# A change to a kernel

A Trainium2 kernel in Tile for eight cores. Each change is traced through the code before it is run; then its result is given, and at the end why.

## The inputs

From the reference program:

~~~python
kernel_name = 'mk_recurrent_d2_jaxref_r8_0ba7a1'
~~~

The reference program's inputs, by name, type and shape, before any split over the cores:

~~~text
L0_attn_x: bfloat16 [4, 256, 512]
L0_attn_wq: bfloat16 [512, 512]
L0_attn_wk: bfloat16 [512, 512]
L0_attn_wv: bfloat16 [512, 512]
L0_attn_wo: bfloat16 [512, 512]
L0_ffn_gate_w: bfloat16 [8, 512]
L0_ffn_gate_b: bfloat16 [8]
L0_ffn_expert_w: bfloat16 [8, 512, 512]
L0_ffn_expert_b: bfloat16 [8, 512]
L1_attn_w_qkv: bfloat16 [768, 512]
L1_attn_b_qkv: bfloat16 [768]
L1_attn_w_dense: bfloat16 [512, 512]
L1_attn_b_dense: bfloat16 [512]
L1_ffn_router_w: bfloat16 [4, 512]
L1_ffn_A: bfloat16 [4, 16, 512]
L1_ffn_B: bfloat16 [4, 512, 16]
~~~

## The kernel

This version passes the check below.

~~~python
import numpy as np
import ml_dtypes
import concourse.bass as bass
from concourse import mybir
from concourse.libnrt import (
    PhysicalAddress,
    get_dma_mask_from_physical,
    logical_to_physical_core_id,
)
F32 = mybir.dt.float32
BF = mybir.dt.bfloat16
H = mybir.dt.float16
U32 = mybir.dt.uint32
ALU = mybir.AluOpType
ACTF = mybir.ActivationFunctionType
AX = mybir.AxisListType
NEG = -1.0e30
EPS = 1e-5
def input_shard_spec():
    return {
        "L0_attn_x": (("core_a", "core_b"), None, None),
        "L0_attn_wq": ("hbm", None),
        "L0_attn_wk": ("hbm", None),
        "L0_attn_wv": ("hbm", None),
        "L1_attn_w_qkv": ("hbm", None),
        "L1_attn_b_qkv": ("hbm",),
    }
def _tables():
    p = np.arange(128)
    th = np.arange(256).astype(np.float32)
    inv = (1.0 / np.float32(1e6) ** (np.arange(0, 16, 2, dtype=np.float32) / np.float32(16))).astype(np.float32)
    fr = (th[:, None] * inv[None, :]).astype(np.float32)
    emb = np.concatenate([fr, fr], -1)
    c1, s1 = np.cos(emb), np.sin(emb)
    s1 = np.concatenate([-s1[:, :8], s1[:, 8:]], -1)
    c0, s0 = np.cos(th), np.sin(th)
    tab = np.zeros((128, 80), np.float32)
    for b in range(2):
        r = p + 128 * b
        tab[:, 3 * b], tab[:, 3 * b + 1], tab[:, 3 * b + 2] = c0[r], s0[r], -s0[r]
        tab[:, 16 + 16 * b : 32 + 16 * b] = c1[r]
        tab[:, 48 + 16 * b : 64 + 16 * b] = s1[r]
    cst = np.zeros((128, 520 + 1024), np.float32)
    cst[:, 0:128] = np.eye(128)
    cst[:, 256:384] = np.where(p[None, :] > p[:, None], NEG, 0)
    cst[:, 384:512] = np.where(p[:, None] > p[None, :], NEG, 0)
    cst[:, 512:520] = np.arange(8)[None, :]
    for i in range(4):
        src = 32 * ((p // 32 + i) % 4) + p % 32
        cst[:, 520 + 128 * i : 648 + 128 * i] = cst[src, 256:384]
        cst[:, 1032 + 128 * i : 1160 + 128 * i] = cst[src, 384:512]
    return tab, cst.astype(ml_dtypes.bfloat16)
def _pair_target(arm):
    me = arm.logical
    rank = me % 8
    dst = me - rank + (rank ^ 1)
    ps, pd = _phys(arm, me), _phys(arm, dst)
    return PhysicalAddress.from_phys(pd), get_dma_mask_from_physical(ps, pd)
def _phys(arm, logical):
    return logical_to_physical_core_id(logical, arm.node_id_4, trn_type="TRN2")
def _to_zero(arm, rank):
    me = arm.logical - arm.logical % 8 + rank
    ps, pd = _phys(arm, me), _phys(arm, arm.logical - arm.logical % 8)
    return PhysicalAddress.from_phys(pd), get_dma_mask_from_physical(ps, pd)
def kernel(tc, ins, outs):
    nc = tc.nc
    v, s, g, te, sy = nc.vector, nc.scalar, nc.gpsimd, nc.tensor, nc.sync
    tab_np, cst_np = _tables()
    tab_d = nc.inline_tensor(tab_np, name="tab_d")
    cst_d = nc.inline_tensor(cst_np, name="cst_d")
    idh_d = nc.inline_tensor(np.eye(128, dtype=np.float16), name="idh_d")
    x = ins["L0_attn_x"]
    out = outs[0]
    groups = [list(range(8))]
    ENG = mybir.EngineType
    with (
        tc.sbuf_pool(name="one", bufs=1) as one,
        tc.sbuf_pool(name="wk", bufs=2) as wk,
        tc.psum_pool(name="psA", bufs=7) as psA,
        tc.psum_pool(name="psB", bufs=1) as psB,
    ):
        xt = [one.tile([128, 512], BF, name=f"x{b}") for b in range(2)]
        sy.dma_start(out=xt[0][:], in_=x[0, 0:128, :])
        s.dma_start(out=xt[1][:], in_=x[0, 128:256, :])
        half = s.partition_id() % 2
        xo_ = one.tile([128, 512], BF, name="xown")
        s.dma_start(out=xo_[:], in_=x[0, bass.ds(half * 128, 128), :])
        cst = one.tile([128, 1544], BF, name="cst")
        idh = one.tile([128, 128], H, name="idh")
        sy.dma_start(out=idh[:], in_=idh_d[:, :])
        warm = one.tile([128, 1], F32, name="warm")
        g.memset(warm[:], 0.0)
        s.activation(warm[:], warm[:], ACTF.Tanh)
        tab = one.tile([128, 80], F32, name="tab")
        s.dma_start(out=tab[:], in_=tab_d[:, :])
        s.dma_start(out=cst[:], in_=cst_d[:, :])
        def wT(name, src, rows):
            t = one.tile([128, 4, rows], BF, name=name)
            sy.dma_start_transpose(out=t[:], in_=src)
            return t
        def wN(name, src):
            n = src.shape[0] // 128
            t = one.tile([128, n, 512], BF, name=name)
            sy.dma_start(out=t[:], in_=src.rearrange("(o p) c -> p o c", p=128))
            return t
        gw = one.tile([12, 512], BF, name="gw")
        gb = one.tile([128, 8], BF, name="gb")
        eb = one.tile([8, 512], BF, name="eb")
        bq = one.tile([1, 384], BF, name="bq")
        bd = one.tile([1, 512], BF, name="bd")
        bn = one.tile([128, 4, 4, 16], BF, name="bn")
        s.dma_start(out=gw[0:8, :], in_=ins["L0_ffn_gate_w"][:, :])
        s.dma_start(out=gw[8:12, :], in_=ins["L1_ffn_router_w"][:, :])
        s.dma_start(out=gb[:], in_=ins["L0_ffn_gate_b"][:].unsqueeze(0).to_broadcast([128, 8]))
        wkT = wT("wkT", ins["L0_attn_wk"][:, :], 256)
        wqT = wT("wqT", ins["L0_attn_wq"][:, :], 256)
        wvT = wT("wvT", ins["L0_attn_wv"][:, :], 256)
        ewT = []
        for e in range(8):
            ewT.append(wT(f"ewT{e}", ins["L0_ffn_expert_w"][e, :, :], 512))
            if e == 0:
                sy.dma_start(out=eb[:], in_=ins["L0_ffn_expert_b"][:, :])
        woT = wT("woT", ins["L0_attn_wo"][:, :], 512)
        wqkvT = wT("wqkvT", ins["L1_attn_w_qkv"][:, :], 384)
        aT = wT("aT", ins["L1_ffn_A"][:, :, :].flatten_outer_dims(), 64)
        sy.dma_start(out=bq[:], in_=ins["L1_attn_b_qkv"][:].unsqueeze(0))
        wdn = wN("wdn", ins["L1_attn_w_dense"][:, :])
        sy.dma_start(out=bd[:], in_=ins["L1_attn_b_dense"][:].unsqueeze(0))
        for e in range(4):
            sy.dma_start(out=bn[:, :, e, :], in_=ins["L1_ffn_B"][e, :, :].rearrange("(o p) r -> p o r", p=128))
        idb = cst[:, 0:128]
        triS2, triS, triT = cst[:, 128:384], cst[:, 256:384], cst[:, 384:512]
        ms = tc.manual_schedule(engines={ENG.PE, ENG.DVE, ENG.Activation, ENG.Pool})
        ms.__enter__()
        onesb = one.tile([128, 128], BF, name="onesb")
        g.memset(onesb[:], 1.0)
        kpads, qpads = [], []
        for i, val in enumerate((-4.0, -16.0)):
            kp = one.tile([128, 2, 16, 32], H, name=f"kp{i}")
            qp = one.tile([128, 2, 16, 32], H, name=f"qp{i}")
            kpads.append(kp)
            qpads.append(qp)
        ev = [one.tile([128, 7, 256], BF, name=f"ev{i}") for i in range(2)]
        def pads(i):
            g.memset(kpads[i][:], 0.0)
            g.memset(kpads[i][:, :, :, 16:17], (-4.0, -16.0)[i])
            g.memset(qpads[i][:], 0.0)
        pads(0)
        mhalf = one.tile([128, 1], F32, name="mhalf")
        v.memset(mhalf[:], -0.5)
        def rstd(mv, name):
            rs = one.tile([128, 1], F32, name="rs" + name)
            ve = wk.tile([128, 1], F32, name="ve")
            v.tensor_scalar(ve[:], mv[:, 1:2], EPS, None, op0=ALU.add)
            g.tensor_tensor(rs[:], ve[:], mhalf[:], op=ALU.pow)
            return rs
        def layernorm(src, name):
            st = wk.tile([128, 6], F32, name="st")
            mv = one.tile([128, 2], F32, name="mv" + name)
            v.bn_stats(st[:], src)
            v.bn_aggr(mv[:], st[:])
            return mv, rstd(mv, name)
        def normed(src, mv, rs, name):
            xn = one.tile([128, 512], H, name="xn" + name)
            v.tensor_scalar(xn[:], src, mv[:, 0:1], rs[:], op0=ALU.subtract, op1=ALU.mult)
            return xn
        def transpose4(dst, src, copy):
            ps = psA.tile([128, 4, 128], H, name="psa")
            for c in range(4):
                te.transpose(ps[:, c, :], src[:, c * 128 : (c + 1) * 128], idh[:])
            copy(dst, ps[:])
        def vcopy(d, a):
            v.tensor_copy(d, a)
        def scopy(d, a):
            s.activation(d, a, ACTF.Copy)
        xnT = one.tile([128, 4, 2, 128], H, name="xnT")
        mv_a, rs_a = layernorm(xt[0][:], "00")
        st1 = wk.tile([128, 6], F32, name="st")
        v.bn_stats(st1[:], xt[1][:])
        xn_a = normed(xt[0][:], mv_a, rs_a, "00")
        mv_b = one.tile([128, 2], F32, name="mv01")
        v.bn_aggr(mv_b[:], st1[:])
        rs_b = rstd(mv_b, "01")
        transpose4(xnT[:, :, 0, :], xn_a[:], vcopy)
        xn_b = normed(xt[1][:], mv_b, rs_b, "01")
        transpose4(xnT[:, :, 1, :], xn_b[:], vcopy)
        va0 = one.tile([128, 2, 16, 17], H, name="va0")
        g.memset(va0[:, :, :, 16:17], 1.0)
        va1 = one.tile([128, 2, 4, 17], H, name="va1")
        g.memset(va1[:, :, :, 16:17], 1.0)
        iota8 = one.tile([128, 8], F32, name="iota8")
        g.tensor_copy(iota8[:], cst[:, 512:520])
        for t in ev:
            g.memset(t[:], 0.0)
        def proj(w, b):
            ps = psA.tile([128, 256], F32, name="psa")
            for c in range(4):
                te.matmul(ps[:], lhsT=xnT[:, c, b, :], rhs=w[:, c, :], start=c == 0, stop=c == 3)
            return ps
        def rope0(ps, b, pad, between):
            pv = ps[:].rearrange("p (h n t) -> p h n t", n=8, t=2)
            a = wk.tile([128, 16, 8, 2], F32, name="ra")
            s.activation(a[:], pv, ACTF.Copy, scale=tab[:, 3 * b : 3 * b + 1])
            o = pad[:, b, :, 0:16].rearrange("p h (n t) -> p h n t", t=2)
            v.scalar_tensor_tensor(o[:, :, :, 0], pv[:, :, :, 1], tab[:, 3 * b + 2 : 3 * b + 3], a[:, :, :, 0], op0=ALU.mult, op1=ALU.add)
            between()
            v.scalar_tensor_tensor(o[:, :, :, 1], pv[:, :, :, 0], tab[:, 3 * b + 1 : 3 * b + 2], a[:, :, :, 1], op0=ALU.mult, op1=ALU.add)
            between()
        def turn(dst, pad, b, scale, copy):
            ps = psA.tile([128, 4, 128], H, name="psa")
            for c in range(4):
                te.transpose(ps[:, c, :], pad[:, b, 4 * c : 4 * c + 4, :].rearrange("p h r -> p (h r)"), idh[:])
            if copy is s:
                s.activation(dst[:, :, b, :], ps[:], ACTF.Copy, scale=scale)
            else:
                v.tensor_scalar(dst[:, :, b, :], ps[:], scale, None, op0=ALU.mult)
        gT = one.tile([128, 4, 12], BF, name="gT")
        xTo = one.tile([128, 4, 128], BF, name="xTo")
        def top(lg):
            m8 = wk.tile([128, 8], F32, name="m8")
            i8 = wk.tile([128, 8], U32, name="i8")
            f8 = wk.tile([128, 8], F32, name="f8")
            v.max(m8[:], lg)
            yield
            v.max_index(i8[:], m8[:], lg)
            yield
            v.tensor_copy(f8[:], i8[:])
            yield
            tops.append((m8, f8))
        tops = []
        oh = one.tile([128, 8], BF, name="oh")
        psls = []
        def gate_steps():
            st = wk.tile([128, 6], F32, name="st")
            mv0 = one.tile([128, 2], F32, name="mvown")
            v.bn_stats(st[:], xo_[:])
            yield
            v.bn_aggr(mv0[:], st[:])
            yield
            rs0 = rstd(mv0, "own")
            yield
            psl = psls[0]
            t8 = wk.tile([128, 8], F32, name="t8")
            v.tensor_scalar(t8[:], psl[:, 1, :], mv0[:, 0:1], None, op0=ALU.mult)
            yield
            lg = wk.tile([128, 8], F32, name="lg")
            v.tensor_tensor(lg[:], psl[:, 0, :], t8[:], op=ALU.subtract)
            yield
            v.scalar_tensor_tensor(lg[:], lg[:], rs0[:], gb[:], op0=ALU.mult, op1=ALU.add)
            yield
            yield from top(lg[:])
            v.tensor_scalar(oh[:], iota8[:], tops[0][1][:, 0:1], None, op0=ALU.is_equal)
            yield
        gate = gate_steps()
        def gstep():
            next(gate, 0)
        def nop():
            pass
        kT0 = one.tile([128, 4, 2, 128], H, name="kT0")
        qT0 = one.tile([128, 4, 2, 128], H, name="qT0")
        pk0 = proj(wkT, 0)
        rope0(pk0, 0, kpads[0], nop)
        pq0 = proj(wqT, 0)
        rope0(pq0, 0, qpads[0], nop)
        psg = psB.tile([128, 4, 12], BF, name="psb")
        for c in range(4):
            te.transpose(psg[:, c, :], gw[:, c * 128 : (c + 1) * 128], cst[0:12, 0:12])
        scopy(gT[:], psg[:])
        turn(kT0, kpads[0], 0, 1.0, s)
        pk1 = proj(wkT, 1)
        psx = psB.tile([128, 4, 128], BF, name="psb")
        for c in range(4):
            te.transpose(psx[:, c, :], xo_[:, c * 128 : (c + 1) * 128], idb)
        turn(qT0, qpads[0], 0, 0.25, v)
        rope0(pk1, 1, kpads[0], nop)
        scopy(xTo[:], psx[:])
        pq1 = proj(wqT, 1)
        for _ in range(3):
            gstep()
        psl = psB.tile([128, 2, 8], F32, name="psb")
        psls.append(psl)
        for c in range(4):
            te.matmul(psl[:, 1, :], lhsT=onesb[:], rhs=gT[:, c, 0:8], start=c == 0, stop=c == 3)
        for c in range(4):
            te.matmul(psl[:, 0, :], lhsT=xTo[:, c, :], rhs=gT[:, c, 0:8], start=c == 0, stop=c == 3, skip_group_check=True)
        rope0(pq1, 1, qpads[0], gstep)
        def vproj():
            ps = psB.tile([128, 2, 256], F32, name="psb")
            for b in range(2):
                for c in range(4):
                    te.matmul(ps[:, b, :], lhsT=xnT[:, c, b, :], rhs=wvT[:, c, :], start=c == 0, stop=c == 3, skip_group_check=True)
            scopy(va0[:, :, :, 0:16], ps[:].rearrange("p b (h d) -> p b h d", d=16))
        rows = [slice(32 * i, 32 * i + 32) for i in range(4)]
        class attention:
            def __init__(self, name, kT, qT, qpad, scale, va_of):
                self.kT, self.qT, self.qpad, self.scale, self.va = kT, qT, qpad, scale, va_of
                self.ctx = one.tile([128, 2, 256], H, name="ctx" + name)
                self.ctxT = one.tile([128, 2, 2, 128], H, name="ctxT" + name)
                self.qTm = one.tile([128, 4, 2, 128], H, name="qTm" + name)
                self.p0, self.p1 = [None] * 4, {}
            def quad(self, n=4):
                return [psA.tile([128, 2, 2, 128], F32, name="psa") for _ in range(n)]
            def mask(self, ps, tri, part):
                off = 520 if tri is triS else 1032
                for i in range(4):
                    for r in range(4):
                        c = (r + i) % 4
                        d = ps[i][rows[c], :, :, :].rearrange("p a b k -> p (a b) k") if part is None else ps[i][rows[c], :, part, :]
                        t = cst[rows[r], off + 128 * i : off + 128 * i + 128].unsqueeze(1).to_broadcast([32, d.shape[1], 128])
                        te.matmul(d, lhsT=idb[rows[r], 32 * r : 32 * r + 32], rhs=t, start=True, stop=False, skip_group_check=True, tile_position=(32 * r, 32 * c))
            def pre(self):
                self.ps0 = self.quad()
                self.mask(self.ps0, triS, None)
            def s_b0(self, f, mid):
                ps = self.ps0
                for c in range(4):
                    for gg in range(4):
                        te.matmul(ps[gg][:, c // 2, c % 2, :], lhsT=self.qT[rows[gg], c, 0, :], rhs=self.kT[rows[gg], c, 0, :], start=False, stop=True, skip_group_check=True)
                mid()
                qp = self.qpad[:, 0, :, 16].rearrange("p (c g) -> p c g", g=4)
                for gg in range(4):
                    v.tensor_reduce(qp[:, :, gg], ps[gg][:].rearrange("p a b k -> p (a b) k"), axis=AX.X, op=ALU.max)
                    f(0)
            def s_b1(self, x):
                ps = self.quad()
                self.mask(ps, triS, 1)
                for cc in range(2):
                    for gg in range(4):
                        te.matmul(ps[gg][:, cc, :, :], lhsT=self.qT[rows[gg], 2 * x + cc, 1, :], rhs=self.kT[rows[gg], 2 * x + cc, :, :], start=False, stop=True, skip_group_check=True)
                qp = self.qpad[:, 1, 8 * x : 8 * x + 8, 16].rearrange("p (c g) -> p c g", g=4)
                for gg in range(4):
                    v.tensor_reduce(qp[:, :, gg], ps[gg][:].rearrange("p c b k -> p c (b k)"), axis=AX.X, op=ALU.max)
            def m_t(self, b, c0, c1):
                pm = psB.tile([128, c1 - c0, 128], H, name="psb")
                for c in range(c0, c1):
                    te.transpose(pm[:, c - c0, :], self.qpad[:, b, 4 * c : 4 * c + 4, :].rearrange("p h r -> p (h r)"), idh[:])
                s.activation(self.qTm[:, c0:c1, b, :], pm[:], ACTF.Copy, scale=self.scale)
            def t_b0(self):
                ps = self.quad()
                self.mask(ps, triT, None)
                for c in range(4):
                    for gg in range(4):
                        te.matmul(ps[gg][:, c // 2, c % 2, :], lhsT=self.kT[rows[gg], c, 0, :], rhs=self.qTm[rows[gg], c, 0, :], start=False, stop=True, skip_group_check=True)
                for gg in range(4):
                    pt = wk.tile([128, 4, 128], H, name=f"p0{gg}")
                    s.activation(pt[:], ps[gg][:].rearrange("p a b k -> p (a b) k"), ACTF.Exp)
                    self.p0[gg] = pt
            def t_b1(self, x):
                ps = self.quad()
                self.mask(ps, triT, 1)
                for cc in range(2):
                    for kb in range(2):
                        for gg in range(4):
                            te.matmul(ps[gg][:, cc, kb, :], lhsT=self.kT[rows[gg], 2 * x + cc, kb, :], rhs=self.qTm[rows[gg], 2 * x + cc, 1, :], start=False, stop=True, skip_group_check=True)
                for gg in range(4):
                    pt = wk.tile([128, 2, 2, 128], H, name=f"p1{gg}")
                    s.activation(pt[:], ps[gg][:], ACTF.Exp)
                    self.p1[x, gg] = pt
            def norm(self, po, b, h0, n):
                rec = wk.tile([128, 16], F32, name="rec")
                v.reciprocal(rec[:, 0:n], po[:, 0:n, 16])
                v.tensor_tensor(self.ctx[:, b, 16 * h0 : 16 * (h0 + n)].rearrange("p (h d) -> p h d", d=16), po[:, 0:n, 0:16], rec[:, 0:n].unsqueeze(2).to_broadcast([128, n, 16]), op=ALU.mult)
            def pv_b0(self):
                po = psA.tile([128, 16, 17], F32, name="psa")
                for gg in range(4):
                    for c in range(4):
                        te.matmul(po[:, 4 * c + gg, :], lhsT=self.p0[gg][:, c, :], rhs=self.va(0, 4 * c + gg), start=True, stop=True, skip_group_check=True)
                self.norm(po, 0, 0, 16)
            def pv_b1(self, x):
                po = psA.tile([128, 8, 17], F32, name="psa")
                for gg in range(4):
                    for cc in range(2):
                        hl = 4 * cc + gg
                        for kb in range(2):
                            te.matmul(po[:, hl, :], lhsT=self.p1[x, gg][:, cc, kb, :], rhs=self.va(kb, 8 * x + hl), start=kb == 0, stop=kb == 1, skip_group_check=True)
                self.norm(po, 1, 8 * x, 8)
            def ctx_t(self, b):
                pc = psB.tile([128, 2, 128], H, name="psb")
                for x in range(2):
                    te.transpose(pc[:, x, :], self.ctx[:, b, x * 128 : (x + 1) * 128], idh[:])
                scopy(self.ctxT[:, b, :, :], pc[:])
            def run(self, f, mid, scale):
                self.s_b0(f, mid)
                self.s_b1(0)
                f(1)
                self.m_t(0, 0, 4)
                self.t_b0()
                f(2)
                self.s_b1(1)
                f(3)
                self.m_t(1, 0, 2)
                self.t_b1(0)
                self.pv_b0()
                f(4)
                self.m_t(1, 2, 4)
                self.t_b1(1)
                f(5)
                self.pv_b1(0)
                self.ctx_t(0)
                f(6)
                self.pv_b1(1)
                f(7)
                self.ctx_t(1)
                return self.ctxT
        ohT = one.tile([8, 128], BF, name="ohT")
        ohB = one.tile([128, 8, 128], H, name="ohB")
        xe = one.tile([128, 8, 4, 128], H, name="xe")
        psy = psA.tile([128, 512], F32, name="psa")
        hg = g.partition_id() % 2
        def moe_steps():
            pso = psB.tile([8, 128], BF, name="psb")
            te.transpose(pso[:], oh[:], idb)
            scopy(ohT[:], pso[:])
            for i in range(2):
                psd = psB.tile([128, 4, 128], F32, name="psb")
                for e in range(4):
                    te.matmul(psd[:, e, :], lhsT=oh[:, 4 * i + e : 4 * i + e + 1].to_broadcast([128, 128]), rhs=idb, start=True, stop=True, skip_group_check=True)
                scopy(ohB[:, 4 * i : 4 * i + 4, :], psd[:])
                for e in range(4 * i, 4 * i + 4):
                    g.tensor_tensor(xe[:, e, :, :].unsqueeze(2), xnT[:, :, bass.ds(hg, 1), :], ohB[:, e, :].unsqueeze(1).unsqueeze(1).to_broadcast([128, 4, 1, 128]), op=ALU.mult)
                yield
            te.matmul(psy[:], lhsT=ohT[:], rhs=eb[:], start=True, stop=False)
            for e in range(8):
                for c in range(4):
                    te.matmul(psy[:], lhsT=xe[:, e, c, :], rhs=ewT[e][:, c, :], start=False, stop=(e == 7 and c == 3))
                    yield
        def flipw(dst, src, n, cc):
            ps = psA.tile([128, n, 128], BF, name="psa")
            for ob in range(n):
                te.transpose(ps[:, ob, :], src[:, ob, cc * 128 : (cc + 1) * 128], idb)
            scopy(dst[:, cc, :], ps[:].rearrange("p n o -> p (n o)"))
        wdT = one.tile([128, 4, 512], BF, name="wdT")
        bT = one.tile([64, 512], BF, name="bT")
        moe = moe_steps()
        def fill(n):
            for _ in range(n):
                if next(moe, 0) == 0:
                    break
        def fill0(i):
            fill((0, 2, 3, 5, 6, 6, 4, 3)[i])
        def mid0():
            turn(kT0, kpads[0], 1, 1.0, s)
            turn(qT0, qpads[0], 1, 0.25, s)
            for _ in range(8):
                gstep()
            fill(2)
            vproj()
        att0 = attention("0", kT0, qT0, qpads[0], 0.25, lambda b, h: va0[:, b, h, :])
        att0.pre()
        cT0 = att0.run(fill0, mid0, 0.25)
        def silu_u(ps, name):
            th = wk.tile([128, 512], F32, name="th")
            s.activation(th[:], ps, ACTF.Tanh, scale=0.5)
            u = wk.tile([128, 512], F32, name="u")
            v.scalar_tensor_tensor(u[:], th[:], 1.0, ps, op0=ALU.add, op1=ALU.mult)
            return u
        cF = [one.tile([128, 4, 128], H, name=f"cF{i}") for i in range(2)]
        xF = one.tile([128, 2, 4, 128], H, name="xF")
        g.tensor_copy(ev[0][0:1, 0, 0:1], woT[0:1, 0, 0:1])
        g.tensor_copy(ev[0][0:1, 0, 1:2], wqkvT[0:1, 0, 0:1])
        g.tensor_copy(ev[0][0:1, 0, 2:3], aT[0:1, 0, 0:1])
        cc_cm = tc.collective(replica_groups=groups, shared_outs=[cF[0][:], cF[1][:], xF[:], ev[0][:], ev[1][:]], sems=5)
        coll = cc_cm.__enter__()
        pads(1)
        def swap(k, dst_of, src_of, own_src_of):
            sem = coll.sems[k]
            for arm in tc.SwitchCoreId([ENG.Pool], n=512):
                pa, mask = _pair_target(arm)
                h = (arm.logical % 8) & 1
                coll.remote_dma(dst_of(h), src_of(1 - h), remote_sem=sem, pid=pa.pnc, routing_id=pa.rid, dma_engine_mask=mask)
                g.tensor_copy(dst_of(h), own_src_of(h))
                coll.wait_inc(sem, bin(mask).count("1"), acquire=[dst_of(1 - h)])
        swap(0, lambda h: cF[0][:, 2 * h : 2 * h + 2, :], lambda b: cT0[:, b, :, :], lambda b: cT0[:, b, :, :])
        fill(40)
        u0 = silu_u(psy[:], "0")
        pss = [psA.tile([128, 256], F32, name="psa") for _ in range(2)]
        for hh in range(2):
            for c in range(4):
                te.matmul(pss[hh][:], lhsT=cF[0][:, c, :], rhs=woT[:, c, 256 * hh : 256 * hh + 256], start=c == 0, stop=c == 3)
        def gate_w(u, ps, hh):
            w = wk.tile([128, 256], F32, name="w")
            v.scalar_tensor_tensor(w[:], u[:, 256 * hh : 256 * hh + 256], 0.5, ps, op0=ALU.mult, op1=ALU.mult)
            return w
        x1 = one.tile([128, 512], F32, name="x1")
        st2 = wk.tile([128, 2, 6], F32, name="st2")
        w = [None, None]
        w[0] = gate_w(u0, pss[0][:], 0)
        w[1] = gate_w(u0, pss[1][:], 1)
        for hh in range(2):
            cs = slice(256 * hh, 256 * hh + 256)
            v.tensor_tensor(x1[:, cs], w[hh][:], xo_[:, cs], op=ALU.add)
        for hh in range(2):
            v.bn_stats(st2[:, hh, :], x1[:, 256 * hh : 256 * hh + 256])
        mv1 = one.tile([128, 2], F32, name="mv1")
        v.bn_aggr(mv1[:], st2[:])
        rs1 = rstd(mv1, "1")
        xn1 = normed(x1[:], mv1, rs1, "1")
        psb_ = psA.tile([64, 512], BF, name="psa")
        for ob in range(4):
            te.transpose(psb_[:, ob * 128 : (ob + 1) * 128], bn[:, ob, :, :].rearrange("p e r -> p (e r)"), idb)
        scopy(bT[:], psb_[:])
        for cc in range(4):
            flipw(wdT, wdn, 4, cc)
        pq = []
        for b in range(2):
            ps = psA.tile([128, 4, 6, 16], F32, name="psa")
            te.matmul(ps[:].rearrange("p k m d -> p (k m d)"), lhsT=onesb[0:1, :], rhs=bq[:], start=True, stop=False)
            pq.append(ps)
        xn1T = one.tile([128, 4, 128], H, name="xn1T")
        transpose4(xn1T[:], xn1[:], vcopy)
        swap(1, lambda h: xF[:, h, :, :], lambda b: xn1T[:], lambda b: xn1T[:])
        psr = psB.tile([128, 2, 64], F32, name="psb")
        for c in range(4):
            te.matmul(psr[:, 0, :], lhsT=xn1T[:, c, :], rhs=aT[:, c, :], start=c == 0, stop=c == 3)
        for c in range(4):
            te.matmul(psr[:, 1, 0:4], lhsT=xn1T[:, c, :], rhs=gT[:, c, 8:12], start=c == 0, stop=c == 3)
        lg4 = one.tile([128, 8], F32, name="lg4")
        g.memset(lg4[:], -3.0e38)
        v.tensor_copy(lg4[:, 0:4], psr[:, 1, 0:4])
        for _ in top(lg4[:]):
            pass
        m8, f8 = tops[1]
        df = wk.tile([128, 4], F32, name="df")
        v.tensor_tensor(df[:, 0:1], m8[:, 1:2], m8[:, 0:1], op=ALU.subtract)
        s.activation(df[:, 1:2], df[:, 0:1], ACTF.Exp)
        v.tensor_scalar(df[:, 2:3], df[:, 1:2], 1.0, None, op0=ALU.add)
        v.reciprocal(df[:, 3:4], df[:, 2:3])
        g4 = wk.tile([128, 2, 4], F32, name="g4")
        v.tensor_scalar(df[:, 2:3], df[:, 3:4], 4.0, None, op0=ALU.mult)
        v.tensor_scalar(g4[:, 0, :], iota8[:, 0:4], f8[:, 1:2], df[:, 1:2], op0=ALU.is_equal, op1=ALU.mult)
        v.scalar_tensor_tensor(g4[:, 1, :], iota8[:, 0:4], f8[:, 0:1], g4[:, 0, :], op0=ALU.is_equal, op1=ALU.add)
        v.tensor_scalar(g4[:, 0, :], g4[:, 1, :], df[:, 2:3], None, op0=ALU.mult)
        mid = wk.tile([128, 4, 16], BF, name="mid")
        v.tensor_tensor(mid[:], psr[:, 0, :].rearrange("p (e r) -> p e r", e=4), g4[:, 0, :].unsqueeze(2).to_broadcast([128, 4, 16]), op=ALU.mult)
        midT = wk.tile([64, 128], BF, name="midT")
        def lora_steps():
            psm = psB.tile([64, 128], BF, name="psb")
            te.transpose(psm[:], mid[:].rearrange("p e r -> p (e r)"), idb)
            scopy(midT[:], psm[:])
            yield
            te.matmul(psd1[:], lhsT=midT[:], rhs=bT[:], start=True, stop=True)
            yield
        psd1 = psA.tile([128, 512], F32, name="psa")
        kT1 = one.tile([128, 4, 2, 128], H, name="kT1")
        qT1 = one.tile([128, 4, 2, 128], H, name="qT1")
        att1 = attention("1", kT1, qT1, qpads[1], 1.0 / 16, lambda b, h: va1[:, b, h // 4, :])
        att1.pre()
        for b in range(2):
            pf = pq[b][:].rearrange("p k m d -> p (k m d)")
            for c in range(4):
                te.matmul(pf, lhsT=xF[:, b, c, :], rhs=wqkvT[:, c, :], start=False, stop=c == 3)
        def rope1(b):
            ps = pq[b]
            c16, s16 = tab[:, 16 + 16 * b : 32 + 16 * b], tab[:, 48 + 16 * b : 64 + 16 * b]
            def bc(a, n):
                return a.unsqueeze(1).unsqueeze(1).to_broadcast([128, 4, 5, n])
            t1 = wk.tile([128, 4, 5, 16], H, name="r1")
            t2 = wk.tile([128, 4, 5, 16], H, name="r2")
            v.tensor_tensor(t1[:], ps[:, :, 0:5, :], bc(c16, 16), op=ALU.mult)
            v.tensor_tensor(t2[:, :, :, 0:8], ps[:, :, 0:5, 8:16], bc(s16[:, 0:8], 8), op=ALU.mult)
            v.tensor_tensor(t2[:, :, :, 8:16], ps[:, :, 0:5, 0:8], bc(s16[:, 8:16], 8), op=ALU.mult)
            g.tensor_tensor(
                kpads[1][:, b, :, :].rearrange("p (k i) d -> p k i d", k=4)[:, :, :, 0:16],
                t1[:, :, 4:5, :].to_broadcast([128, 4, 4, 16]), t2[:, :, 4:5, :].to_broadcast([128, 4, 4, 16]), op=ALU.add)
            v.tensor_tensor(qpads[1][:, b, :, :].rearrange("p (k i) d -> p k i d", k=4)[:, :, :, 0:16], t1[:, :, 0:4, :], t2[:, :, 0:4, :], op=ALU.add)
            s.activation(va1[:, b, :, 0:16], ps[:, :, 5, :], ACTF.Copy)
        rope1(0)
        turn(qT1, qpads[1], 0, 1.0 / 16, v)
        turn(kT1, kpads[1], 0, 1.0, s)
        rope1(1)
        def mid1():
            turn(qT1, qpads[1], 1, 1.0 / 16, s)
            turn(kT1, kpads[1], 1, 1.0, s)
        lora = lora_steps()
        def fill1(i):
            if 0 < i < 3:
                next(lora, 0)
        cT1 = att1.run(fill1, mid1, 1.0 / 16)
        swap(2, lambda h: cF[1][:, 2 * h : 2 * h + 2, :], lambda b: cT1[:, b, :, :], lambda b: cT1[:, b, :, :])
        u1 = silu_u(psd1[:], "1")
        pss1 = [psA.tile([128, 256], F32, name="psa") for _ in range(2)]
        for hh in range(2):
            te.matmul(pss1[hh][:], lhsT=onesb[0:1, :], rhs=bd[:, 256 * hh : 256 * hh + 256], start=True, stop=False)
        for hh in range(2):
            for c in range(4):
                te.matmul(pss1[hh][:], lhsT=cF[1][:, c, :], rhs=wdT[:, c, 256 * hh : 256 * hh + 256], start=False, stop=c == 3)
        for hh in range(2):
            cs = slice(256 * hh, 256 * hh + 256)
            xo = one.tile([128, 256], BF, name=f"xo{hh}")
            wh = gate_w(u1, pss1[hh][:], hh)
            v.tensor_tensor(xo[:], wh[:], x1[:, cs], op=ALU.add)
            for arm in tc.SwitchCoreId([ENG.Pool], n=512):
                rank = arm.logical % 8
                if rank == 0:
                    total = sum(bin(_to_zero(arm, r)[1]).count("1") for r in range(1, 8))
                    coll.wait_inc(coll.sems[3 + hh], total, acquire=[ev[hh][:]])
                else:
                    pa, mask = _to_zero(arm, rank)
                    coll.remote_dma(ev[hh][:, rank - 1, :], xo[:], remote_sem=coll.sems[3 + hh], pid=pa.pnc, routing_id=pa.rid, dma_engine_mask=mask)
            flat = out[:, :, :].rearrange("b (h p) f -> p (b h) f", p=128)
            sy.dma_start(out=flat[:, 0, cs], in_=xo[:])
            (sy, s)[hh].dma_start(out=flat[:, 1:8, cs], in_=ev[hh][:])
        ms.__exit__(None, None, None)
        cc_cm.__exit__(None, None, None)
~~~

## The check

Each version is built for the chip and then run in the instruction-level simulator with its race detector on. The run must end, and the outputs must be finite and agree with the reference within bounds. A version can fail by a data race, a semaphore race, a deadlock, NaN or inf, wrong values, a read of memory that it has not written, or a refusal by the build. The simulator fills memory that was never written with NaN and refuses most reads of bytes that still belong to an earlier tile. Tile gives a tile its slot at its first write; tiles of one tag take their slots in the order in which the code first writes them, while other ready work may be reordered; a deadlock over slots is found when the kernel is built.

## Change 1, to the kernel above

~~~diff
--- before.py
+++ after.py
@@ -228,7 +228,8 @@
             yield
             tops.append((m8, f8))
         tops = []
-        oh = one.tile([128, 8], BF, name="oh")
+        oh = one.tile([128, 8], F32, name="oh")
+        ohb = one.tile([128, 8], BF, name="ohb")
         psls = []
         def gate_steps():
             st = wk.tile([128, 6], F32, name="st")
@@ -250,6 +251,7 @@
             yield
             yield from top(lg[:])
             v.tensor_scalar(oh[:], iota8[:], tops[0][1][:, 0:1], None, op0=ALU.is_equal)
+            g.tensor_copy(ohb[:], oh[:])
             yield
         gate = gate_steps()
         def gstep():
@@ -402,28 +404,33 @@
                 f(7)
                 self.ctx_t(1)
                 return self.ctxT
+        xnTo = one.tile([128, 4, 1, 128], H, name="xnTo")
+        hg = g.partition_id() % 2
+        g.tensor_copy(xnTo[:], xnT[:, :, bass.ds(hg, 1), :])
         ohT = one.tile([8, 128], BF, name="ohT")
-        ohB = one.tile([128, 8, 128], H, name="ohB")
-        xe = one.tile([128, 8, 4, 128], H, name="xe")
-        psy = psA.tile([128, 512], F32, name="psa")
-        hg = g.partition_id() % 2
+        yacc = one.tile([128, 512], F32, name="yacc")
         def moe_steps():
+            for e in range(8):
+                ps = psA.tile([128, 512], F32, name="psa")
+                for c in range(4):
+                    te.matmul(ps[:], lhsT=xnTo[:, c, 0, :], rhs=ewT[e][:, c, :], start=c == 0, stop=c == 3)
+                    if c == 3:
+                        ye = yacc if e == 0 else wk.tile([128, 512], F32, name="ye")
+                        s.activation(ye[:], ps[:], ACTF.Copy, scale=oh[:, e : e + 1])
+                        if e == 0:
+                            yield
+                            continue
+                        (v if e == 7 else g).tensor_tensor(yacc[:], yacc[:], ye[:], op=ALU.add)
+                    yield
+        def moe_bias():
             pso = psB.tile([8, 128], BF, name="psb")
-            te.transpose(pso[:], oh[:], idb)
+            te.transpose(pso[:], ohb[:], idb)
             scopy(ohT[:], pso[:])
-            for i in range(2):
-                psd = psB.tile([128, 4, 128], F32, name="psb")
-                for e in range(4):
-                    te.matmul(psd[:, e, :], lhsT=oh[:, 4 * i + e : 4 * i + e + 1].to_broadcast([128, 128]), rhs=idb, start=True, stop=True, skip_group_check=True)
-                scopy(ohB[:, 4 * i : 4 * i + 4, :], psd[:])
-                for e in range(4 * i, 4 * i + 4):
-                    g.tensor_tensor(xe[:, e, :, :].unsqueeze(2), xnT[:, :, bass.ds(hg, 1), :], ohB[:, e, :].unsqueeze(1).unsqueeze(1).to_broadcast([128, 4, 1, 128]), op=ALU.mult)
-                yield
-            te.matmul(psy[:], lhsT=ohT[:], rhs=eb[:], start=True, stop=False)
-            for e in range(8):
-                for c in range(4):
-                    te.matmul(psy[:], lhsT=xe[:, e, c, :], rhs=ewT[e][:, c, :], start=False, stop=(e == 7 and c == 3))
-                    yield
+            ps = psA.tile([128, 512], F32, name="psa")
+            te.matmul(ps[:], lhsT=ohT[:], rhs=eb[:], start=True, stop=True)
+            ye = wk.tile([128, 512], F32, name="ye")
+            scopy(ye[:], ps[:])
+            g.tensor_tensor(yacc[:], yacc[:], ye[:], op=ALU.add)
         def flipw(dst, src, n, cc):
             ps = psA.tile([128, n, 128], BF, name="psa")
             for ob in range(n):
@@ -437,14 +444,17 @@
                 if next(moe, 0) == 0:
                     break
         def fill0(i):
-            fill((0, 2, 3, 5, 6, 6, 4, 3)[i])
+            if i == 1:
+                vproj()
+                moe_bias()
+            fill((0, 4, 4, 4, 4, 4, 2, 2)[i])
         def mid0():
             turn(kT0, kpads[0], 1, 1.0, s)
-            turn(qT0, qpads[0], 1, 0.25, s)
             for _ in range(8):
                 gstep()
-            fill(2)
-            vproj()
+            fill(4)
+            turn(qT0, qpads[0], 1, 0.25, s)
+            fill(4)
         att0 = attention("0", kT0, qT0, qpads[0], 0.25, lambda b, h: va0[:, b, h, :])
         att0.pre()
         cT0 = att0.run(fill0, mid0, 0.25)
@@ -472,7 +482,7 @@
                 coll.wait_inc(sem, bin(mask).count("1"), acquire=[dst_of(1 - h)])
         swap(0, lambda h: cF[0][:, 2 * h : 2 * h + 2, :], lambda b: cT0[:, b, :, :], lambda b: cT0[:, b, :, :])
         fill(40)
-        u0 = silu_u(psy[:], "0")
+        u0 = silu_u(yacc[:], "0")
         pss = [psA.tile([128, 256], F32, name="psa") for _ in range(2)]
         for hh in range(2):
             for c in range(4):
~~~

### Trace

1. Hunks in order.
   - `oh` changes from BF to F32, and `ohb` (BF, [128, 8]) is added.
   - `gate_steps` gains `g.tensor_copy(ohb[:], oh[:])`.
   - `ohB`, `xe` and `psy` go. `xnTo` (fp16 [128,4,1,128]) and `yacc` (F32 [128,512]) come. `moe_steps` now uses one `psa` tile per expert and a rotating `ye` in `wk`. A new `moe_bias` uses `psb`, `psa` and `ye`.
   - `fill0` gets a new schedule and calls `vproj()` and `moe_bias()` at i == 1. `mid0` is reordered.
   - `silu_u` reads `yacc` rather than `psy`.

2. Gate count: is `oh` emitted before an expert uses it? The generator yields after bn_stats, bn_aggr, rstd, t8, lg subtract, lg scale, three times in `top`, and after `oh`: ten yields. Three steps run before `psl`, two inside `rope0(pq1, ...)`, and up to eight in `mid0`. The remaining five therefore run before `fill(4)`. `tops.append` runs on the resume after the third `top` yield, just before `tops[0][1][:, 0:1]` is read. `oh` and `ohb` both exist before the first expert's activation and before `moe_bias`.

3. Types. `scale=oh[:, e : e + 1]` is an F32 per-partition scalar, the same form as `scale=tab[:, 3 * b : 3 * b + 1]`, whose `tab` is also F32. The Trainium skill's ScalarE page allows a [128,1] pointer scale. `te.transpose(pso[:], ohb[:], idb)` has BF input, BF identity and BF output. The bias matmul multiplies BF `ohT` [8,128] by BF `eb` [8,512] into 512 F32 columns, exactly one bank. The expert matmul takes fp16 `xnTo` and BF `ewT`; `xe` was fp16 too. No GpSimd operand lies in PSUM: `ye`, `yacc`, `ohb` and `xnTo` are all in SBUF.

4. `xnTo`: who writes it and when? `hg` is now taken before `g.tensor_copy(xnTo[:], xnT[:, :, bass.ds(hg, 1), :])`, and both sides have shape [128,4,1,128]. Both halves of `xnT` come from the two `transpose4` calls near the start, before this copy. The Pool instructions ahead of it include `rstd(mv0, "own")`, emitted by the third gate step. That needs only `mv0` from VectorE, so Pool is not held by anything later. Readers on PE come in `mid0`, after the copy; Tile orders them. `hg` is the core's parity, the same selection as before, and matches the half used for `xo_`.

5. Expert loop by hand. For e = 0, c = 0..2 each yield. At c = 3, `ye` is `yacc`, activation writes it, then `yield` and `continue`; this is the last trip of the inner loop, so four yields. For e = 1, c = 3 writes a fresh `ye`, Pool adds it to `yacc`, and the common yield follows; again four. Middle trip e = 4 is identical. For e = 7, VectorE does the add. Total 32 yields.
   The fills give 4 + 4 in `mid0`, zero in the four calls `f(0)`, then 4,4,4,4,4,2,2: 8 + 20 + 4 = 32. So e = 0 and 1 finish in `mid0`, e = 2..6 at f(1)..f(5), and e = 7 is split over f(6) and f(7). `next` returns None for a yield, so `fill` does not stop early, and `fill(40)` only ends the generator.

6. Accumulation order. `moe_bias` runs at f(1) before `fill`, when e = 1 is finished, so `yacc` has already been written by e = 0. Its Pool add therefore reads initialised bytes. The adds are e1, bias, e2..e6 on Pool, then e7 on VectorE. Could the Pool-to-VectorE handover race? All are tracked reads and writes of one tile, so Tile waits across engines. Consecutive Pool adds keep each core on its own partitions; the Trainium skill's GPSIMD warning concerns reads of partitions a different core wrote, which does not occur.
   `u0` reads `yacc` after f(7), again a tracked read. Every two-input VectorE add starts at partition 0 on both inputs, so the quadrant hang does not apply.

7. PSUM `psa`, seven slots. `att0.pre()` holds four until the reduces after `mid()`, leaving three. `mid0` first-writes turn k, e0, turn q, e1. The fourth needs one earlier tile freed. Turn k is freed by a ScalarE activation that waits only on PE; its `kpads` data is from `rope0(pk1, ...)`. E0 is freed by an activation that waits on `oh`, whose VectorE steps all stand before the reduces. Can PE wait on a reduce here? Only slots of `turn` and expert tiles are needed, so no.
   `s_b1(0)` then wants four slots: the reduces of ps0 wait only on matmuls already emitted, so slots free. At f(1) the bias and e2 tiles take further slots, each with its activation emitted directly after. No cycle through ScalarE appears, since each activation's inputs were emitted earlier.

8. The split e = 7 tile: it stays open over `pv_b1(1)`, which first-writes `po`, and over nothing else in `psa`. One held slot plus one is well under seven once the exponentials have read the quads. Does `po` with `start=True` clear the open group's bits? The Trainium skill's PSUM page limits the clearing to the bank of the output; two live `psa` tiles occupy different banks, so the group's sum survives. Its stop is at c = 3, before the activation reads.

9. `psb`, one slot. After `psl`, the next writer is now `vproj` at f(1), then `pso`, then `m_t(0, 0, 4)`. `psl` was last read by the lg subtract, emitted in `rope0(pq1, ...)`. `vproj` is released by its `scopy` and `pso` by the copy to `ohT`, each emitted at once. Is `va0` ready for its reader? Its first reader is `pv_b0`, after `m_t(1, 0, 2)` and `t_b1(0)`, well past f(1). Column 16 is set by the earlier Pool memset.

10. The moved `turn(qT0, qpads[0], 1, 0.25, s)`: `s_b0` reads block 0 of `qT` only, and `s_b1(0)` reads block 1 after `mid()` returns. The write still precedes the read.

11. `ye`, two slots. The third `ye` (e2) waits for the e1 add. Pool's queue ahead of it holds `xnTo` and `ohb`, none waiting on a later ScalarE instruction. For e7 the add is on VectorE, after `norm` of `pv_b1(1)`, which waits only on PE. The next ScalarE work, `ctx_t(1)`, is not needed by it. No loop.

12. Space and leftovers. Removed per partition: 2048 + 8192 bytes. Added: 1024 + 2048 + 2·2048, plus small vectors. SBUF shrinks. `psy`, `ohB` and `xe` have no remaining reader; the later `psd1` is separate.

13. Values. For 0/1 `oh`, Σ oh[e]·(xn·W_e) + ohᵀ·eb equals the earlier product with masked inputs, up to F32 summation order; each unselected expert contributes a finite product times zero. Nothing narrows the sum, as `yacc` and `ye` are F32.

14. Weighing: no fault survived. The riskiest new access is the bias add into `yacc` ahead of e2; it is closed by `fill(4)` twice in `mid0`, which puts e = 0's write first. The second risk, PE waiting for a `psa` slot in `mid0`, is closed by the activation following turn k's tile and each expert tile. The forecast is that the version passes.

Verdict before the run: it passes the check (chance of passing: 90 in 100).

### Result

The version passed the check.

## Why change 1 passed

A near version read memory that it had not written, or went out of bounds:

~~~text
concourse.bass_interp.WorkerFailure: Worker process crashed during simulation: 1 (exit code 1), 2 (exit code 1), 3 (exit code 1), 4 (exit code 1), 5 (exit code 1), 6 (exit code 1), 7 (exit code 1), 8 (exit code 1)
Worker 1 raised RuntimeError: Attempt to read data for sbuf tensor yacc_317 (id: 74) accessed memory that's uninitialized
(The other workers' errors are in this exception's `raised`, and on stderr.)
~~~

From that version to this one:

~~~diff
--- before.py
+++ after.py
@@ -416,6 +416,9 @@
                     te.matmul(ps[:], lhsT=xnTo[:, c, 0, :], rhs=ewT[e][:, c, :], start=c == 0, stop=c == 3)
                     if c == 3:
-                        ye = wk.tile([128, 512], F32, name="ye")
+                        ye = yacc if e == 0 else wk.tile([128, 512], F32, name="ye")
                         s.activation(ye[:], ps[:], ACTF.Copy, scale=oh[:, e : e + 1])
+                        if e == 0:
+                            yield
+                            continue
                         (v if e == 7 else g).tensor_tensor(yacc[:], yacc[:], ye[:], op=ALU.add)
                     yield
@@ -426,5 +429,7 @@
             ps = psA.tile([128, 512], F32, name="psa")
             te.matmul(ps[:], lhsT=ohT[:], rhs=eb[:], start=True, stop=True)
-            scopy(yacc[:], ps[:])
+            ye = wk.tile([128, 512], F32, name="ye")
+            scopy(ye[:], ps[:])
+            g.tensor_tensor(yacc[:], yacc[:], ye[:], op=ALU.add)
         def flipw(dst, src, n, cc):
             ps = psA.tile([128, n, 128], BF, name="psa")
~~~

The weakest place is the first use of `yacc`, which has no memset. Its first writer must precede every add in the order in which the code is traced. `mid0` calls `fill(4)` twice, and these eight steps complete experts e = 0 and e = 1. `moe_bias` is called only at `f(1)`, after `mid0` has returned.

What keeps this right is `ye = yacc if e == 0 else wk.tile(...)`. Expert 0's `s.activation` writes the whole [128, 512] of `yacc`, and `continue` skips the add. The Pool add of e = 1 then reads written bytes. The bias goes into its own `ye` and is added, so it does not overwrite the sum.

The near version had `scopy(yacc[:], ps[:])` in `moe_bias`, while e = 0 already ran `tensor_tensor(yacc[:], yacc[:], ye[:], ...)` in `mid0`. The message says that a read of `yacc_317` met uninitialized memory. It names no instruction; the e = 0 Pool add is the first read of `yacc` in the traced order, no write of `yacc` stands before it, and every other access of `yacc` is ordered behind it. Had that read been let through, the later `scopy` would also have overwritten the e = 0 and e = 1 terms (not run).

The rule is the check's own: the simulator refuses most reads of memory never written, this one among them. Tile's dependencies follow traced order, so they cannot bring a later write ahead of an earlier read.

On a chip. No chip run of this version is shown, and a pass in the simulator leaves that open.

The trace in hindsight. The forecast was right, and steps 5 and 6 decided it: 8 + 20 + 4 = 32 steps, with e = 0 writing `yacc` before the bias add at `f(1)`. Step 4 says of the Pool `rstd` that it "needs only `mv0` from VectorE"; the Pool `pow` reads `ve[:]` and `mhalf[:]`, both written by VectorE, `ve` from `mv0`. The conclusion there stands, because both writes are emitted earlier. The other counts hold on recounting: ten gate yields, five left for `mid0`, 10240 bytes removed against 7168 added before small vectors. The pass settles, for the build and simulator, the doubts about `psa` and `ye` slots in steps 7 and 11.

To carry over. When a fused accumulation is replaced by a running sum in a tile that nothing clears, step the generators by hand to find which term is emitted first, and check that this term writes the tile rather than adds to it.
